# A change to a kernel

A Trainium2 kernel in raw Bass. Each change is traced through the code before it is run; then its result is given, and at the end why.

## The inputs

From the reference program:

~~~python
kernel_name = 'mk_seq_preln_d1_jaxref_r4_89ed1e'
_drawn_inputs = setup_inputs
def setup_inputs(seed: int=0):
    np.random.seed(seed)
    _w = jnp.asarray
    def _L0_attn_setup():
        import jax, jax.numpy as jnp
        import numpy as np
        ALPHA = 1.2
        A = 1.0
        BANDWIDTH = 1.0
        D_INTRINSIC = 2
        SPHERE_RADIUS = 1.0
        NUM_HEADS = 16
        HIDDEN = 256
        HEAD_DIM = HIDDEN // NUM_HEADS
        EPS = 1e-07
        def _l2norm(t):
            n = jnp.sqrt(jnp.sum(t * t, axis=-1, keepdims=True))
            return t / jnp.maximum(n, 1e-12)
        key = jax.random.key(seed)
        k1, k2, k3, k4, k5 = jax.random.split(key, 5)
        B, S = (2, 512)
        scale = 0.02
        return {'x': jax.random.normal(k1, (B, S, HIDDEN), dtype=jnp.float32), 'w_qkv': jax.random.normal(k2, (3 * HIDDEN, HIDDEN), dtype=jnp.float32) * scale, 'b_qkv': jnp.zeros((3 * HIDDEN,), dtype=jnp.float32), 'w_out': jax.random.normal(k3, (HIDDEN, HIDDEN), dtype=jnp.float32) * scale, 'b_out': jnp.zeros((HIDDEN,), dtype=jnp.float32)}
    _L0_attn_in = _L0_attn_setup()
    def _L0_ffn_setup():
        import jax, jax.numpy as jnp
        import numpy as np
        TOP_K = 2
        key = jax.random.key(seed)
        ks = jax.random.split(key, 8)
        B, S, D = (2, 512, 256)
        N_r, N_s = (16, 2)
        u = jax.random.normal(ks[0], (B, S, D), dtype=jnp.float32)
        centroids = jax.random.normal(ks[1], (N_r, D), dtype=jnp.float32)
        expert_biases = jnp.zeros((N_r,), dtype=jnp.float32)
        Wr = jax.random.normal(ks[2], (N_r, D, D), dtype=jnp.float32) * (1.0 / np.sqrt(D))
        br = jax.random.normal(ks[3], (N_r, D), dtype=jnp.float32) * 0.01
        Ws = jax.random.normal(ks[4], (N_s, D, D), dtype=jnp.float32) * (1.0 / np.sqrt(D))
        bs = jax.random.normal(ks[5], (N_s, D), dtype=jnp.float32) * 0.01
        return {'u': u, 'centroids': centroids, 'expert_biases': expert_biases, 'Wr': Wr, 'br': br, 'Ws': Ws, 'bs': bs}
    _L0_ffn_in = _L0_ffn_setup()
    _d = {'L0_attn_x': _L0_attn_in['x'], 'L0_attn_w_qkv': _L0_attn_in['w_qkv'], 'L0_attn_b_qkv': _L0_attn_in['b_qkv'], 'L0_attn_w_out': _L0_attn_in['w_out'], 'L0_attn_b_out': _L0_attn_in['b_out'], 'L0_ffn_centroids': _L0_ffn_in['centroids'], 'L0_ffn_expert_biases': _L0_ffn_in['expert_biases'], 'L0_ffn_Wr': _L0_ffn_in['Wr'], 'L0_ffn_br': _L0_ffn_in['br'], 'L0_ffn_Ws': _L0_ffn_in['Ws'], 'L0_ffn_bs': _L0_ffn_in['bs']}
    _x0 = _d['L0_attn_x']
    _d['L0_attn_x'] = jax.random.normal(jax.random.fold_in(jax.random.key(seed), 1), (2, 2048, 256), dtype=_x0.dtype)
    del _x0
    return _d
def setup_inputs(seed=0):
    import zlib
    import numpy as np
    out = dict(_drawn_inputs(seed))
    spreads = {'L0_attn_b_qkv': (0.0, 0.1),
     'L0_attn_b_out': (0.0, 0.1),
     'L0_ffn_expert_biases': (0.0, 0.8)}
    factors = {'L0_attn_w_qkv': 8.0, 'L0_ffn_br': 8.0, 'L0_ffn_bs': 8.0}
    for name, (base, spread) in spreads.items():
        noise = np.random.default_rng([zlib.crc32(name.encode()), seed]).standard_normal(out[name].shape)
        drawn = base * np.exp(spread * noise) if base else spread * noise
        out[name] = jnp.asarray(drawn.astype(out[name].dtype))
    for name, factor in factors.items():
        out[name] = (out[name] * factor).astype(out[name].dtype)
    return out
~~~

## The kernel

This version passes the check below. Parts that the changes do not touch are left out, as marked.

~~~python
import concourse.bass as bass
from concourse import mybir
from contextlib import ExitStack
def pre_ln_arccos_attention_moe_kernel(nc, x, w_qkv, b_qkv, w_out, b_out, centroids, expert_biases,
                                       Wr, br, Ws, bs, out):
    fp32 = mybir.dt.float32
    bf16 = mybir.dt.bfloat16
    ALU = mybir.AluOpType
    ACT = mybir.ActivationFunctionType
    AX = mybir.AxisListType
    B, S, D = x.shape
    P = 128
    HD = 16
    H = D // HD
    NH = B * H
    KT = S // P
    BT = KT // 2
    NB = 2 * NH
    KC = D // P
    NR = Wr.shape[0]
    NS = Ws.shape[0]
    G = 4
    NG = B * S // (G * P)
    GPB = NG // B
# ... lines 25 to 32 left out
    qk_parts = nc.dram_tensor("qk_parts", (2, 3, NH, HD, S), bf16, kind="Internal").ap()
    head_out = nc.dram_tensor("head_out", (NH, 4, 32, 512), fp32, kind="Internal").ap()
    row_scale = nc.dram_tensor("row_scale", (NH, 4, 512), fp32, kind="Internal").ap()
    NE = NR + 1
    NC = (NE + 1) // 2
    NX = NR + NS
    expert_w = nc.dram_tensor("expert_w", (NC, P, KC, 2 * D), fp32, kind="Internal").ap()
    ctx = ExitStack()
    with ctx:
        def sb(name, shape, dt):
            return ctx.enter_context(nc.sbuf_tensor(name, shape, dt))
        def pb(name, shape, dt):
            return ctx.enter_context(nc.psum_tensor(name, shape, dt))
        def sem(name):
            return ctx.enter_context(nc.semaphore(name))
        X = sb("X", [P, 2, BT, S], fp32)
        V = sb("V", [P, NH, KT, HD], fp32)
        cosc = sb("cosc", [P, 2, S], fp32)
        stacks = sb("stacks", [P, 2, 2, S], bf16)
        vp = sb("vp", [P, 4, 32], fp32)
        ncol = sb("ncol", [P, BT], fp32)
# ... lines 54 to 61 stand in the diff
        u2_t = sb("u2_t", [P, 2, KC, P], fp32)
        gate2 = sb("gate2", [P, 2, NX], fp32)
        gate2_t = sb("gate2_t", [NX, 2, P], fp32)
# ... lines 65 to 71 stand in the diff
        at = [0]
        def carve(dims, dt=fp32, parts=P):
            n = 1
            for d in dims:
                n *= d
            words = n if dt == fp32 else n // 2
            v = flat[0:parts, at[0]:at[0] + words]
            at[0] += words
            assert at[0] <= 2 * BT * S
            if dt != fp32:
                v = v.bitcast(dt)
            if len(dims) == 1:
                return v
            names = "abcd"[:len(dims)]
            return v.rearrange("p (" + " ".join(names) + ") -> p " + " ".join(names),
                               **{m: d for m, d in zip(names, dims)})
        psum = pb("psum", [P, 8, 512], fp32)
# ... lines 89 to 95 stand in the diff
        sq = [carve([2 * D]) for _ in range(2)]
        qn = [carve([2 * D]) for _ in range(2)]
        rest = [carve([2 * D]) for _ in range(2)]
        parts = [carve([3, 2 * D], bf16) for _ in range(4)]
        parts_t = [carve([12, GT], bf16) for _ in range(2)]
# ... lines 101 to 111 stand in the diff
        ssum = [carve([2 * H]) for _ in range(2)]
        norm = [carve([2 * H]) for _ in range(2)]
        rnorm = [carve([2 * H]) for _ in range(2)]
# ... lines 115 to 118 left out
        made = sem("made")
        w_in = sem("w_in")
        w_ps = sem("w_ps")
# ... lines 122 to 127 stand in the diff
        var_ok = sem("var_ok")
        sd_ok = sem("sd_ok")
# ... lines 130 to 142 left out
        pt0_ps = sem("pt0_ps")
        pt1_ps = sem("pt1_ps")
# ... lines 145 to 150 stand in the diff
            if not isinstance(value, int) or value > 0:
                engine.wait_ge(semaphore, value)
        held = sem("held")
        def hold(engine, semaphore, value):
            engine.wait_ge(semaphore, value)
            engine.sem_inc(held, 1)
        TURNS = NG // 2
        NT = NG * G
        def real(k, j):
            return not isinstance(k, int) or 0 <= 2 * G * k + j < NT
        def weight_piece(i):
# ... lines 162 to 170 left out
            return cen_t[:, :, :], bank[:, 0:KC * NR].rearrange("p (k n) -> p k n", k=KC)
        def on(stage, k, j):
            if real(k, j):
                stage(k, j)
        def slots(engine, slot):
            for j in range(2 * G):
                slot(0, j)
# ... lines 178 to 185 stand in the diff
                def load(g, m):
                    pool.dma_start(xin[m], x_rows[bass.ds(g * GT, GT), :].rearrange("(j p) d -> p j d", p=P)
                                   ).then_inc(x_in[m], 16)
                load(0, 0)
# ... lines 190 to 196 stand in the diff
                nc.gpsimd.memset(vp[:, :, :], 0.0).then_inc(made, 1)
                pool.wait_ge(made, 7)
                for m in (ident, identb):
                    nc.gpsimd.affine_select(out=m[:, :], in_=m[:, :], compare_op=ALU.not_equal, fill=1.0,
                                            base=0, pattern=[[-1, P]], channel_multiplier=1).then_inc(made, 1)
                nc.gpsimd.memset(vp[:, :, 17:18], 1.0).then_inc(made, 1)
                for e in range(NR):
                    nc.gpsimd.memset(order[:, e:e + 1], float(NR - e)).then_inc(made, 1)
                nc.gpsimd.memset(gate2[:, :, NR:NX], 1.0 / NS).then_inc(made, 1)
                with pool.Fori(1, TURNS) as k:
                    for m in range(2):
                        hold(pool, x_used, (2 * k + m - 1) * G)
                        load(2 * k + m, m)
# ... lines 210 to 223 stand in the diff
                    if wide == 2 * D:
                        sp.wait_ge(w_sb[1], 4 + c)
                    sp.dma_start(expert_w[c, :, :, 0:wide], stage[c % 2][:, :, 0:wide]).then_inc(we_out[c % 2], 16)
                def step(k, m):
                    hold(sp, pt0_ok, (2 * k + m) * G + G)
                    hold(sp, pt1_ok, (2 * k + m) * G + G)
                    for c in range(4):
                        for p in range(3):
                            dst = qk_parts[c // 2, p, bass.ds((k // (GPB // 2)) * H + c % 2 * 8, 8), :,
                                           bass.ds((k % (GPB // 2)) * 2 * GT + m * GT, GT)]
# ... lines 234 to 242 stand in the diff
            @block.scalar
            def _(act):
                for i in range(0, 8 + NE, 2):
# ... lines 246 to 248 left out
                    dst, src = weight_piece(i)
                    nc.scalar.activation(dst, src, ACT.Copy,
                                         scale=1.0 / NS if i == 5 + NE else 1.0).then_inc(w_sb[0], 1)
# ... lines 252 to 261 left out
                def squares(k, j):
# ... lines 263 to 265 left out
                    nc.scalar.activation(sq[j % 2], ps_qk[j % 2], ACT.Square).then_inc(sq_ok, 1)
# ... lines 267 to 270 left out
                def norms(k, j):
                    act.wait_ge(ss_ok, 2 * G * k + j + 1)
                    nc.scalar.activation(norm[j % 2], ssum[j % 2], ACT.Sqrt).then_inc(norm_ok, 1)
                def high(k, j):
# ... lines 275 to 277 left out
                    nc.scalar.activation(parts[j % 4][:, 0, :], qn[j % 2], ACT.Copy).then_inc(hi_ok, 1)
                def middle(k, j):
                    act.wait_ge(rest_ok, 2 * G * k + j + 1)
                    nc.scalar.activation(parts[j % 4][:, 1, :], rest[j % 2], ACT.Copy).then_inc(mid_ok, 1)
                def evacuate(k, j):
# ... lines 283 to 286 left out
                    q = j % G * P
                    nc.scalar.activation(parts_t[j // G % 2][:, 0:8, q:q + P],
# ... lines 289 to 300 stand in the diff
                copies(0, 0)
                slots(act, slot)
            @block.vector
            def _(dve):
                def statistics(k, m):
# ... lines 306 to 309 left out
                    hold(dve, dve_step, g * (G + 1) + G)
                    for j in range(G):
                        nc.vector.bn_aggr(mv[:, j, :], stats[:, j, :]).then_inc(var_ok, 1)
                def centre(k, m):
# ... lines 314 to 318 left out
                    for j in range(G):
                        nc.vector.tensor_scalar(xn[m % 2][:, j, :], xin[m % 2][:, j, :], mv[:, j, 0:1],
                                                rstd[:, j:j + 1], ALU.subtract, ALU.mult).then_inc(x_used, 1)
                def sums(k, j):
# ... lines 323 to 325 left out
                    nc.vector.reduce_sum(ssum[j % 2], sq[j % 2].rearrange("p (h d) -> p h d", d=HD),
                                         AX.X).then_inc(ss_ok, 1)
                def unit(k, j):
# ... lines 329 to 335 left out
                    nc.vector.tensor_tensor(qn[j % 2].rearrange("p (h d) -> p h d", d=HD),
                                            ps_qk[j % 2].rearrange("p (h d) -> p h d", d=HD),
                                            rnorm[j % 2].unsqueeze(2).broadcast_to([P, 2 * H, HD]),
                                            ALU.mult).then_inc(qn_ok, 1)
                def remainder(k, j):
# ... lines 341 to 343 left out
                    nc.vector.tensor_tensor(rest[j % 2], qn[j % 2], parts[j % 4][:, 0, :],
                                            ALU.subtract).then_inc(rest_ok, 1)
                def low(k, j):
                    dve.wait_ge(mid_ok, 2 * G * k + j + 1)
                    nc.vector.tensor_tensor(parts[j % 4][:, 2, :], rest[j % 2], parts[j % 4][:, 1, :],
                                            ALU.subtract).then_inc(low_ok, 1)
                def evacuate(k, j):
# ... lines 351 to 354 left out
                    nc.vector.tensor_copy(parts_t[j // G % 2][:, 8:12, q:q + P],
                                          ps_pt[1][:, 0:4 * P].rearrange("p (c n) -> p c n", c=4)
# ... lines 357 to 371 stand in the diff
                    if i >= 10 and i < 6 + NE:
                        dve.wait_ge(we_out[(i - 6) // 2 % 2], (i - 6) // 4 * 16)
                    dst, src = weight_piece(i)
                    nc.vector.tensor_copy(dst, src).then_inc(w_sb[1], 1)
                statistics(0, 0)
                centre(0, 0)
                slots(dve, slot)
# ... lines 379 to 390 stand in the diff
                            last = nc.tensor.transpose(banks[i % 2][:, kc * P:(kc + 1) * P],
                                                       w_nat[:, i, kc * P:(kc + 1) * P], ident[:, :])
                        elif i < 7 + NE:
                            nat = wr_nat[:, i - 6, :, :] if i < 6 + NR else ws_sum if i == 6 + NR else wo_nat
                            for oc in range(KC):
                                last = nc.tensor.transpose(banks[i % 2][:, (kc * KC + oc) * P:(kc * KC + oc + 1) * P],
                                                           nat[:, oc, kc * P:(kc + 1) * P], ident[:, :])
                        else:
# ... lines 399 to 404 stand in the diff
                    g = 2 * k + m
                    pe.wait_ge(x_used, g * G + G)
# ... lines 407 to 412 left out
                def project(k, j):
# ... lines 414 to 418 left out
                    q = j % G * P
                    for dst, a, b in ((ps_qk[j % 2], 0, 2 * D), (ps_v[j % 2], 2 * D, 3 * D)):
# ... lines 421 to 427 stand in the diff
                    pe.wait_ge(low_ok, t + 1)
                    for half, (ok, ps) in enumerate(((pt0_ok, pt0_ps), (pt1_ok, pt1_ps))):
                        wait(pe, ok, t)
                        for b in range(8 * half, 8 + 4 * half):
                            mm = nc.tensor.transpose(ps_pt[half][:, (b - 8 * half) * P:(b - 8 * half + 1) * P],
                                                     parts[j % 4][:, b // 4, b % 4 * P:(b % 4 + 1) * P],
                                                     identb[:, :])
                        mm.then_inc(ps, 1)
                def slot(k, j):
# ... lines 437 to 450 stand in the diff
        log_ok = sem("log_ok")
        recip_ok = sem("recip_ok")
        mult_ps = sem("mult_ps")
        mult_ok = sem("mult_ok")
        atan_ok = sem("atan_ok")
# ... lines 456 to 459 left out
        sum_ps = sem("sum_ps")
# ... lines 461 to 463 left out
        LAST = NB // 4 - 1
# ... lines 465 to 470 stand in the diff
        side_scale = room[:, 3584:4096].rearrange("p (c n) -> p c n", c=KC)
# ... lines 472 to 485 left out
        s_exp, s_eq, s_first, s_left = small(NR), small(NR), small(NR), small(NR)
# ... lines 487 to 506 left out
        side_e_ps = sem("side_e_ps")
# ... lines 508 to 513 stand in the diff
            for m in range(4):
                emit(0, m)
            with engine.Fori(1, SIDE) as k:
# ... lines 517 to 520 left out
            with engine.Fori(SIDE + 1, LAST) as k:
# ... lines 522 to 525 left out
        def has(k, m):
            return not (isinstance(k, int) and 4 * k + m >= NB)
# ... lines 528 to 546 stand in the diff
                    wide = D if c == NC - 1 else 2 * D
                    sp.dma_start(w_ring[c % 3][:, :, 0:wide], expert_w[c, :, :, 0:wide]).then_inc(side_w[c % 3], 16)
                def side_rows(k):
                    t2 = k - SIDE
                    if not isinstance(k, int) or k > SIDE:
                        hold(sp, side_u_ps, t2)
                        hold(sp, side_out, t2 * 16)
                    q = bass.ds((t2 % 2) * 2 * P, 2 * P)
                    for c in range(KC):
                        sp.dma_start(side_raw[:, c, :], head_out[c * 8:(c + 1) * 8, bass.ds(t2 // 2, 1), 0:HD, q].rearrange(
                            "h o r s -> (h o) r s")).then_inc(side_in, 16)
                        sp.dma_start(side_scale[:, c, :],
                                     row_scale[c * 8:(c + 1) * 8, bass.ds(t2 // 2, 1), q].broadcast_to(
                                         [8, HD, 2 * P])).then_inc(side_in, 16)
                    sp.dma_start(rows2[:, :, :], x_rows[bass.ds(t2 * 2 * P, 2 * P), :].rearrange(
                        "(j p) d -> p j d", p=P)).then_inc(side_in, 16)
                def side_before(k, m):
                    if m == 0 and isinstance(k, int) and k == SIDE:
                        sp.wait_ge(head_stored, H * 16)
                        for dst, r in ((side_den, HD), (side_nrow, HD + 1)):
# ... lines 567 to 576 left out
                def side_after(k, m):
# ... lines 578 to 580 left out
                    if m == 3:
                        for c in range(CH2 + 3, NC):
                            side_chunk(k, c)
                        if not (isinstance(k, int) and k == LAST):
                            for c in range(3):
                                side_chunk(k + 1, c)
                        hold(sp, side_e_ok, (k - SIDE + 1) * 2 * NE)
                        sp.dma_start(out_rows[bass.ds((k - SIDE) * 2 * P, 2 * P), :].rearrange(
                            "(j p) d -> p j d", p=P), rows2[:, :, :]).then_inc(side_out, 16)
                def emit(k, m, side=False):
# ... lines 591 to 600 stand in the diff
                        sp.dma_start(head_out[bass.ds(head, 1)].rearrange("o j r s -> (o j r) s"),
# ... lines 602 to 609 stand in the diff
            @block.tensor
            def _(pe):
                def cosines(dst, m, i, q0, n):
                    buf = m // 2 % 2
                    keys = (m % 2 * BT + i) * P
                    return nc.tensor.matmul(dst, stacks[:, 1, buf, keys:keys + P],
                                            stacks[:, 0, buf, q0:q0 + n], start=True, stop=True)
                def clip(k, m, i):
                    for j in range(4):
                        wait(pe, clip_ok, ((4 * k + m) * BT + i) * 4 + j - 1)
                        cosines(ps_clip[j % 2], m, i, j * 512, 512).then_inc(clip_ps, 1)
                def mult(k, m, i):
                    for j in range(4):
                        wait(pe, mult_ok, ((4 * k + m) * BT + i) * 4 + j - 1)
                        cosines(ps_mult[j % 2], m, i, j * 512, 512).then_inc(mult_ps, 1)
                def add(k, m, i):
                    t = (4 * k + m) * BT + i
# ... lines 627 to 629 left out
                    for j in range(4):
                        mm = nc.tensor.matmul(ps_sum[32 * j:32 * j + 32, :], vp[:, i % 4, :],
# ... lines 632 to 634 left out
                    mm.then_inc(sum_ps, 1)
                def side_chunks(k, a, b):
                    for c in range(a, b):
                        pe.wait_ge(side_w[c % 3], ((k - SIDE) * 3 + c // 3 + 1) * 16)
                        wide = D if c == NC - 1 else 2 * D
                        for h in range(2):
                            wait(pe, side_e_ok, (k - SIDE) * 2 * NE + (4 * c + 2 * h - 2 if c else h - 1))
                            dst = ps_side[h][:, 0:wide]
                            for kc in range(KC):
                                mm = nc.tensor.matmul(dst, u2_t[:, h, kc, :], w_ring[c % 3][:, kc, 0:wide],
                                                      start=(kc == 0), stop=(kc == KC - 1 and wide == 2 * D))
                            if wide == D:
                                mm = nc.tensor.matmul(dst, gate2_t[:, h, :], be_rows[:, :], start=False, stop=True)
                            mm.then_inc(side_e_ps, 1)
                def side_work(k, m):
                    t2 = k - SIDE
                    if m == 0:
                        pe.wait_ge(side_attn, t2 + 1)
                        for h in range(2):
                            dst = ps_misc[:, h * D:(h + 1) * D]
# ... lines 655 to 661 stand in the diff
                        for h in range(2):
                            for c in range(KC):
                                mm = nc.tensor.transpose(ps_misc[:, (h * KC + c) * P:(h * KC + c + 1) * P],
                                                         side_u[:, h, c * P:(c + 1) * P], ident[:, :])
                        mm.then_inc(side_u_ps, 1)
                        pe.wait_ge(side_ut, t2 + 1)
                        for h in range(2):
# ... lines 669 to 675 stand in the diff
                        for h in range(2):
                            mm = nc.tensor.transpose(ps_misc[0:NX, h * P:(h + 1) * P], gate2[:, h, :], ident[:, :])
                        mm.then_inc(side_g_ps, 1)
                        side_chunks(k, 0, CH2)
                    if m == 3:
                        pe.wait_ge(side_gt, t2 + 1)
                        side_chunks(k, CH2, NC)
                def emit(k, m, side=False):
                    if m % 2 == 0 and has(k, m + 2):
                        pe.wait_ge(stack_in, (2 * k + m // 2 + 2) * LOADS)
                    for i in range(BT // 2):
# ... lines 687 to 693 left out
                    if has(k, m + 1):
                        for i in range(BT):
# ... lines 696 to 701 left out
                pe.wait_ge(stack_in, 2 * LOADS)
# ... lines 703 to 709 left out
            def _(dve):
                def clip(k, m, i):
                    t = (4 * k + m) * BT + i
                    wait(dve, square_ok, t - 1)
                    for j in range(4):
                        dve.wait_ge(clip_ps, t * 4 + j + 1)
                        nc.vector.tensor_scalar(cosc[:, i % 2, j * 512:(j + 1) * 512], ps_clip[j % 2],
                                                -CLIP, CLIP, ALU.max, ALU.min).then_inc(clip_ok, 1)
                def mult(k, m, i):
# ... lines 719 to 721 left out
                    for j in range(4):
                        dve.wait_ge(mult_ps, t * 4 + j + 1)
                        part = X[:, m % 2, i, j * 512:(j + 1) * 512]
                        nc.vector.tensor_tensor(part, ps_mult[j % 2], part, ALU.mult).then_inc(mult_ok, 1)
                def values(k, m, i):
                    t = (4 * k + m) * BT + i
                    dve.wait_ge(score_ok, t + 1)
                    wait(dve, sum_ps, t - 3)
                    nc.vector.reciprocal(vp[:, i % 4, HD:HD + 1], ncol[:, i:i + 1]).then_inc(nc_ok, 1)
                    dve.wait_ge(nc_ok, t + 1)
                    nc.vector.tensor_scalar(vp[:, i % 4, 0:HD],
                                            V[:, bass.ds(2 * k + m // 2, 1), m % 2 * BT + i, :].rearrange(
                                                "p o d -> p (o d)"),
                                            vp[:, i % 4, HD:HD + 1], None, ALU.mult).then_inc(vp_ok, 1)
# ... lines 736 to 761 left out
                def side_normal(k):
# ... lines 763 to 768 left out
                    for h in range(2):
                        nc.vector.tensor_scalar(side_u[:, h, :], rows2[:, h, :], s_mean[:, h, 0:1],
                                                s_inv[:, h:h + 1], ALU.subtract, ALU.mult).then_inc(side_u_ok, 1)
# ... lines 772 to 779 left out
                    nc.vector.tensor_tensor(s_exp, logits, spread(s_top), ALU.subtract).then_inc(side_l_ok, 1)
                def spread(v):
                    return v.unsqueeze(2).broadcast_to([P, 2, NR])
                def side_choose(k):
# ... lines 784 to 798 left out
                    nc.vector.tensor_tensor(gate2[:, :, 0:NR], s_exp, s_first, ALU.mult).then_inc(side_gate, 1)
# ... lines 800 to 802 left out
                def side_gather(k, a, b):
                    t2 = k - SIDE
                    for c in range(a, b):
                        for h in range(2):
                            dve.wait_ge(side_e_ps, t2 * 2 * NC + 2 * c + h + 1)
# ... lines 808 to 826 left out
                def emit(k, m, side=False):
# ... lines 828 to 844 left out
                    if m % 2 == 1:
                        head = 2 * k + m // 2
                        dve.wait_ge(sum_ps, (head + 1) * KT)
                        wait(dve, head_stored, head * 16)
                        nc.vector.tensor_copy(evac[:, :], ps_sum).then_inc(sum_ok, 1)
                    if side:
# ... lines 851 to 853 left out
                        if m == 3 and isinstance(k, int) and k == SIDE:
                            assert steps[0] == SCALE_STEPS + PAIR_STEPS
                for i in range(BT):
                    clip(0, 0, i)
                for i in range(BT):
# ... lines 859 to 862 left out
            def _(pool):
                def square(k, m, i):
                    t = (4 * k + m) * BT + i
                    pool.wait_ge(clip_ok, t * 4 + 4)
                    wait(pool, sum_ps, t - 2 * BT + 1)
                    nc.gpsimd.tensor_tensor(X[:, m % 2, i, :], cosc[:, i % 2, :], cosc[:, i % 2, :],
                                            ALU.mult).then_inc(square_ok, 1)
                def emit(k, m, side=False):
# ... lines 871 to 879 stand in the diff
                def tiles(m, a, b):
                    return X[:, m % 2, a:b, :]
                def sines(k, m):
                    n = 4 * k + m
                    for i in range(2):
                        act.wait_ge(square_ok, n * BT + (i + 1) * 4)
                        own = tiles(m, 4 * i, 4 * i + 4)
                        nc.scalar.activation(own, own, ACT.Ln, bias=one_c, scale=-1.0).then_inc(log_ok, 1)
                    for a, b in zip(RECIP_STARTS, RECIP_STARTS[1:] + (BT,)):
# ... lines 889 to 891 left out
                    for i in range(4):
                        act.wait_ge(mult_ok, (n * BT + 2 * i + 2) * 4)
                        own = tiles(m, 2 * i, 2 * i + 2)
                        nc.scalar.activation(own, own, ACT.Arctan).then_inc(atan_ok, 1)
                def scores(k, m):
# ... lines 897 to 902 left out
                    for i in range(BT):
                        act.wait_ge(log2_ok, n * 2 + i // 4 + 1)
                        nc.scalar.activation(X[:, m % 2, i, :], X[:, m % 2, i, :], ACT.Exp, scale=POWER,
                                             accum_out=ncol[:, i:i + 1]).then_inc(score_ok, 1)
                def emit(k, m, side=False):
# ... lines 908 to 913 left out
                    if side and m == 2:
                        act.wait_ge(side_l_ok, k - SIDE + 1)
# ... lines 916 to 925 stand in the diff
        raw = carve([KC, GT])
        scale_b = carve([KC, GT])
# ... lines 928 to 931 left out
        acc = [carve([D]) for _ in range(2)]
        u_t = [carve([KC, P]) for _ in range(2)]
        gate = [carve([NX]) for _ in range(2)]
        gate_t = [carve([P], parts=NX) for _ in range(2)]
# ... lines 936 to 941 left out
        expd = carve([NR])
        esum = carve([1])
        resum = carve([1])
        prob = carve([NR])
        m1 = carve([1])
        t1 = carve([NR])
        w1 = carve([1])
        f1 = carve([NR])
        p2 = carve([NR])
        m2 = carve([1])
        t2 = carve([NR])
        w2 = carve([1])
        f2 = carve([NR])
# ... lines 955 to 961 stand in the diff
        scale_out = sem("scale_out")
# ... lines 963 to 973 left out
        l_ps = sem("l_ps")
# ... lines 975 to 983 left out
        def blocks(engine, emit):
            emit(0)
            with engine.Fori(1, GPB - 1) as k:
                emit(k)
            emit(GPB - 1)
        def final(k, j):
            return isinstance(k, int) and k == GPB - 1 and j == G - 1
        with nc.Block() as block:
            @block.gpsimd
            def _(pool):
                for g in gate:
                    nc.gpsimd.memset(g[:, NR:NX], 1.0 / NS).then_inc(t_made, 1)
            @block.sync
# ... lines 997 to 1004 stand in the diff
                def load_raw(k):
                    for c in range(KC):
                        heads = slice(H + c * 8, H + c * 8 + 8)
                        sp.dma_start(raw[:, c, :], head_out[heads, bass.ds(k, 1), 0:HD, :].rearrange(
                            "h o r s -> (h o) r s")).then_inc(raw_in, 16)
                        sp.dma_start(scale_b[:, c, :], row_scale[heads, bass.ds(k, 1), :].broadcast_to(
                            [8, HD, 512])).then_inc(raw_in, 16)
                def load_x(k):
                    sp.dma_start(xres, x_rows[bass.ds((k + GPB) * GT, GT), :].rearrange("(j p) d -> p j d", p=P)
                                 ).then_inc(xres_in, 16)
                def store(k, j):
                    hold(sp, e_ok, (k * G + j + 1) * NE)
                    sp.dma_start(out_rows[bass.ds(((k + GPB) * G + j) * P, P), :], acc[j % 2]).then_inc(rows_out, 16)
                    hold(sp, rows_out, (k * G + j + 1) * 16)
                def emit(k):
                    last = isinstance(k, int) and k == GPB - 1
                    if not last:
                        hold(sp, attn_ok, k * KC + KC)
                        load_raw(k + 1)
                    for j in range(G):
                        store(k, j)
                        if j == G - 2 and not last:
                            hold(sp, x1_ok, (k + 1) * G)
# ... lines 1028 to 1032 left out
            def _(pe):
                pe.wait_ge(t_in, NC * 16)
                pe.wait_ge(t_made, 2)
                def y(k, j):
                    t = k * G + j
                    if j == 0:
                        pe.wait_ge(attn_ok, k * KC + KC)
                    wait(pe, x1_ok, t)
# ... lines 1041 to 1047 stand in the diff
                    pe.wait_ge(u_ok, t + 1)
                    wait(pe, ut_ok, t)
                    for c in range(KC):
                        mm = nc.tensor.transpose(ps_u[:, c * P:(c + 1) * P], u[:, c * P:(c + 1) * P], ident[:, :])
                    mm.then_inc(u_ps, 1)
                def logits(k, j):
                    t = k * G + j
                    pe.wait_ge(ut_ok, t + 1)
# ... lines 1056 to 1062 stand in the diff
                    wait(pe, gt_ok, t)
                    nc.tensor.transpose(ps_g[0:NX, 0:P], gate[j % 2], ident[:, :]).then_inc(g_ps, 1)
                def experts(k, j, c):
                    wait(pe, e_ok, (k * G + j) * NE + (-3, -1, 0, 2, 4, 6, 8, 10, 12)[c])
                    wide = 2 * D if c < NR // 2 else D
                    dst = ps_e[c % 3][:, 0:wide]
                    for kc in range(KC):
                        mm = nc.tensor.matmul(dst, u_t[j % 2][:, kc, :], we_t[c][:, kc, :],
                                              start=(kc == 0), stop=(kc == KC - 1 and wide == 2 * D))
                    if wide == D:
                        pe.wait_ge(gt_ok, k * G + j + 1)
                        mm = nc.tensor.matmul(dst, gate_t[j % 2], be_rows[:, :], start=False, stop=True)
                    mm.then_inc(e_ps, 1)
# ... lines 1076 to 1099 left out
            def _(act):
# ... lines 1101 to 1109 left out
                def exps(k, j):
                    act.wait_ge(top_ok, k * G + j + 1)
                    nc.scalar.activation(expd, ps_l, ACT.Exp, bias=neg_top, accum_out=esum).then_inc(exp_ok, 1)
# ... lines 1113 to 1127 left out
            def _(dve):
# ... lines 1129 to 1145 left out
                def residual(k, j):
# ... lines 1147 to 1150 left out
                    nc.vector.tensor_tensor(x1, ps_y[:, 0:D], xres[:, j, :], ALU.add).then_inc(x1_ok, 1)
                    dve.wait_ge(x1_ok, t + 1)
                    link(nc.vector.bn_stats(stat, x1))
                    dve.sem_inc(held, 1)
                    nc.vector.bn_aggr(mean, stat).then_inc(var2_ok, 1)
                def centred(k, j):
# ... lines 1157 to 1160 left out
                    nc.vector.tensor_scalar(u, x1, mean[:, 0:1], rdev, ALU.subtract, ALU.mult).then_inc(u_ok, 1)
# ... lines 1162 to 1164 left out
                def highest(k, j):
                    dve.wait_ge(l_ps, k * G + j + 1)
                    link(nc.vector.reduce_max(top, ps_l, AX.X))
                    nc.vector.tensor_scalar(neg_top, top, -1.0, None, ALU.mult).then_inc(top_ok, 1)
                def choose(k, j):
# ... lines 1170 to 1183 left out
                    nc.vector.tensor_tensor(gate[j % 2][:, 0:NR], prob, f2, ALU.mult).then_inc(gate_ok, 1)
# ... lines 1185 to 1253 left out
~~~

## The check

Each version is built for the chip and then run in the instruction-level simulator with its race detector on. The run must end, and the outputs must be finite and agree with the reference within bounds. A version can fail by a data race, a semaphore race, a deadlock, NaN or inf, wrong values, a read of memory that it has not written, or a refusal by the build. The simulator fills memory that was never written with NaN and refuses most reads of bytes that still belong to an earlier tile.

## Change 1, to the kernel above

~~~diff
--- before.py
+++ after.py
@@ -54,8 +54,9 @@
         evac = sb("evac", [P, 512], fp32)
         wo_t = sb("wo_t", [P, KC, D], fp32)
         cen_t = sb("cen_t", [P, KC, NR], fp32)
-        bo_row = sb("bo_row", [1, D], fp32)
-        eb_row = sb("eb_row", [1, NR], fp32)
+        NBIAS = 4 * D + NR
+        bias3 = sb("bias3", [3, NBIAS], bf16)
+        ones3 = sb("ones3", [3, P], bf16)
         be_rows = sb("be_rows", [NX, D], fp32)
         order = sb("order", [P, NR], fp32)
         rows2 = sb("rows2", [P, 2, D], fp32)
@@ -65,7 +66,6 @@
         small2 = sb("small2", [P, 256], fp32)
         ident = sb("ident", [P, P], fp32)
         identb = sb("identb", [P, P], bf16)
-        ones = sb("ones", [1, P], fp32)
         consts = sb("consts", [P, 4], fp32)
         one_c, theta_c, eps_c = consts[:, 0:1], consts[:, 1:2], consts[:, 2:3]
         flat = X[:, :, :, :].rearrange("p a b c -> p (a b c)")
@@ -89,7 +89,8 @@
         banks = [psum[:, i, :] for i in range(8)]
         w_nat = carve([6, D])
         w_t = carve([KC, 3 * D])
-        bq_row = carve([3 * D], parts=1)
+        bias_row = carve([NBIAS], parts=1)
+        bias_part = [carve([NBIAS], bf16, parts=1) for _ in range(3)]
         xin = [carve([G, D]) for _ in range(2)]
         xn = [carve([G, D]) for _ in range(2)]
         xn_t = [carve([KC, GT]) for _ in range(2)]
@@ -101,11 +102,11 @@
         stats = carve([G, 6])
         mv = carve([G, 2])
         wr_nat = carve([NR, KC, D])
-        wo_nat = carve([KC, D])
-        cen_nat = carve([D], parts=NR)
+        cen_nat = evac[0:NR, 0:D]
         spare = cosc[:, :, :].rearrange("p a b -> p (a b)")
         ws_nat = spare[:, 0:NS * KC * D].rearrange("p (e c d) -> p e c d", e=NS, c=KC)
         ws_sum = spare[:, NS * KC * D:(NS + 1) * KC * D].rearrange("p (c d) -> p c d", c=KC)
+        wo_nat = spare[:, (NS + 1) * KC * D:(NS + 2) * KC * D].rearrange("p (c d) -> p c d", c=KC)
         stage = [spare[:, 2048 + 1024 * i:3072 + 1024 * i].rearrange("p (k n) -> p k n", k=KC) for i in range(2)]
         sd = carve([G])
         rstd = carve([G])
@@ -122,6 +123,9 @@
         w_sb = [sem(f"w_sb{i}") for i in range(2)]
         e_in = sem("e_in")
         ws_ok = sem("ws_ok")
+        b_in = sem("b_in")
+        bias_ok = sem("bias_ok")
+        b3_in = sem("b3_in")
         we_out = [sem(f"we_out{i}") for i in range(2)]
         x_in = [sem(f"x_in{m}") for m in range(2)]
         x_used = sem("x_used")
@@ -145,6 +149,7 @@
         pt0_ok = sem("pt0_ok")
         pt1_ok = sem("pt1_ok")
         parts_out = [sem(f"parts_out{m}") for m in range(2)]
+        stack_in = sem("stack_in")
         dve_step = sem("dve_step")
         un_step = sem("un_step")
         def wait(engine, semaphore, value):
@@ -178,8 +183,21 @@
             with engine.Fori(1, TURNS - 1) as k:
                 for j in range(2 * G):
                     slot(k, j)
-            for j in range(2 * G + 4):
+            for j in range(2 * G + 3):
                 slot(TURNS - 1, j)
+        def load_stacks(sp, k, h):
+            head, buf = 2 * k + h, h % 2
+            row = 0
+            for part, times in ((0, 3), (1, 3), (2, 2)):
+                for _ in range(times):
+                    sp.dma_start(stacks[row:row + HD, 0, buf, :],
+                                 qk_parts[0, part, bass.ds(head, 1), :, :].rearrange("o d s -> (o d) s")
+                                 ).then_inc(stack_in, 16)
+                    row += HD
+            for row, n in ((0, 3), (3, 3), (6, 2)):
+                sp.dma_start(stacks[row * HD:(row + n) * HD, 1, buf, :],
+                             qk_parts[1, 0:n, bass.ds(head, 1), :, :].rearrange("p o d s -> (p o) d s")
+                             ).then_inc(stack_in, 16)
         with nc.Block() as block:
             @block.gpsimd
             def _(pool):
@@ -190,7 +208,7 @@
                 load(1, 1)
                 nc.gpsimd.memset(ident[:, :], 0.0).then_inc(made, 1)
                 nc.gpsimd.memset(identb[:, :], 0.0).then_inc(made, 1)
-                nc.gpsimd.memset(ones[:, :], 1.0).then_inc(made, 1)
+                nc.gpsimd.memset(ones3[:, :], 1.0).then_inc(made, 1)
                 nc.gpsimd.memset(one_c, 1.0).then_inc(made, 1)
                 nc.gpsimd.memset(theta_c, 1.0 + PI / 2).then_inc(made, 1)
                 nc.gpsimd.memset(eps_c, LN_EPS).then_inc(made, 1)
@@ -210,14 +228,16 @@
             @block.sync
             def _(sp):
                 sp.dma_start(w_nat, w_qkv.rearrange("(c p) d -> p c d", p=P)).then_inc(w_in, 16)
-                sp.dma_start(bq_row, b_qkv.rearrange("(a n) -> a n", a=1)).then_inc(w_in, 16)
+                for a, b, src in ((0, 3 * D, b_qkv), (3 * D, 4 * D, b_out), (4 * D, NBIAS, expert_biases)):
+                    sp.dma_start(bias_row[:, a:b], src.rearrange("(a n) -> a n", a=1)).then_inc(b_in, 16)
                 for dst, src in ((ws_nat.rearrange("p e c d -> p (e c) d"), Ws.rearrange("e (c p) d -> p (e c) d", p=P)),
                                  (wr_nat.rearrange("p e c d -> p (e c) d"), Wr.rearrange("e (c p) d -> p (e c) d", p=P)),
                                  (wo_nat, w_out.rearrange("(c p) d -> p c d", p=P)), (cen_nat, centroids),
-                                 (bo_row[:, :], b_out.rearrange("(a n) -> a n", a=1)),
-                                 (eb_row[:, :], expert_biases.rearrange("(a n) -> a n", a=1)),
                                  (be_rows[0:NR, :], br), (be_rows[NR:NX, :], bs)):
                     sp.dma_start(dst, src).then_inc(e_in, 16)
+                sp.wait_ge(bias_ok, 5)
+                for i in range(3):
+                    sp.dma_start(bias3[i:i + 1, :], bias_part[i]).then_inc(b3_in, 16)
                 for c in range(NC):
                     wide = D if c == NC - 1 else 2 * D
                     sp.wait_ge(w_sb[0], 4 + c)
@@ -234,9 +254,13 @@
                             sp.dma_start(dst, parts_t[m][:, p * 4 + c, :]).then_inc(parts_out[m], 16)
                 for m in range(2):
                     step(0, m)
-                with sp.Fori(1, TURNS) as k:
+                with sp.Fori(1, TURNS - 1) as k:
                     for m in range(2):
                         step(k, m)
+                step(TURNS - 1, 0)
+                for h in range(2):
+                    load_stacks(sp, 0, h)
+                step(TURNS - 1, 1)
                 for m in range(2):
                     sp.wait_ge(parts_out[m], TURNS * 192)
                     sp.wait_ge(we_out[m], (NC + 1 - m) // 2 * 16)
@@ -289,12 +313,12 @@
                                          ps_pt[0].rearrange("p (c n) -> p c n", c=8), ACT.Copy).then_inc(pt0_ok, 1)
                 def slot(k, j):
                     on(squares, k, j)
+                    on(norms, k, j)
+                    on(high, k, j - 1)
+                    on(middle, k, j - 2)
+                    on(evacuate, k, j - 3)
                     if j % G == 0 and real(k, j + G):
                         deviations(k, j // G + 1)
-                    on(norms, k, j - 1)
-                    on(high, k, j - 2)
-                    on(middle, k, j - 3)
-                    on(evacuate, k, j - 4)
                     if j % G == 2 and real(k, j + G - 2):
                         copies(k, j // G + 1)
                 deviations(0, 0)
@@ -357,15 +381,22 @@
                                           ).then_inc(pt1_ok, 1)
                 def slot(k, j):
                     on(sums, k, j)
+                    on(unit, k, j)
+                    on(remainder, k, j - 1)
+                    on(low, k, j - 2)
+                    on(evacuate, k, j - 3)
                     if j % G == 0 and real(k, j + G):
                         statistics(k, j // G + 1)
-                    on(unit, k, j - 1)
-                    on(remainder, k, j - 2)
-                    on(low, k, j - 3)
                     if j % G == 1 and real(k, j + G - 1):
                         centre(k, j // G + 1)
-                    on(evacuate, k, j - 4)
-                dve.wait_ge(e_in, 8 * 16)
+                dve.wait_ge(b_in, 48)
+                for i in range(3):
+                    nc.vector.tensor_copy(bias_part[i], bias_row).then_inc(bias_ok, 1)
+                    dve.wait_ge(bias_ok, 2 * i + 1)
+                    if i < 2:
+                        nc.vector.tensor_tensor(bias_row, bias_row, bias_part[i], ALU.subtract).then_inc(bias_ok, 1)
+                        dve.wait_ge(bias_ok, 2 * i + 2)
+                dve.wait_ge(e_in, 6 * 16)
                 nc.vector.tensor_tensor(ws_sum, ws_nat[:, 0, :, :], ws_nat[:, 1, :, :], ALU.add).then_inc(ws_ok, 1)
                 for i in range(1, 8 + NE, 2):
                     dve.wait_ge(w_ps, i + 1)
@@ -379,12 +410,12 @@
             @block.tensor
             def _(pe):
                 pe.wait_ge(made, 11 + NR)
-                pe.wait_ge(w_in, 32)
+                pe.wait_ge(w_in, 16)
                 for i in range(8 + NE):
                     if i >= 2:
                         pe.wait_ge(w_sb[i % 2], i // 2)
                     if i == 6:
-                        pe.wait_ge(e_in, 8 * 16)
+                        pe.wait_ge(e_in, 6 * 16)
                         pe.wait_ge(ws_ok, 1)
                     for kc in range(KC):
                         if i < 6:
@@ -399,6 +430,7 @@
                             last = nc.tensor.transpose(banks[i % 2][:, kc * NR:(kc + 1) * NR],
                                                        cen_nat[:, kc * P:(kc + 1) * P], ident[0:NR, 0:NR])
                     last.then_inc(w_ps, 1)
+                pe.wait_ge(b3_in, 48)
                 pe.wait_ge(w_sb[0], (9 + NE) // 2)
                 pe.wait_ge(w_sb[1], (8 + NE) // 2)
                 def rows_t(k, m):
@@ -421,7 +453,7 @@
                         for c in range(KC):
                             nc.tensor.matmul(dst, xn_t[j // G][:, c, q:q + P], w_t[:, c, a:b],
                                              start=(c == 0), stop=False)
-                        mm = nc.tensor.matmul(dst, ones[0:1, :], bq_row[0:1, a:b], start=False, stop=True)
+                        mm = nc.tensor.matmul(dst, ones3[:, :], bias3[:, a:b], start=False, stop=True)
                     mm.then_inc(qk_ps, 1)
                 def parts_rows(k, j):
                     t = 2 * G * k + j
@@ -437,14 +469,13 @@
                     on(project, k, j)
                     if j % G == 2 and real(k, j + G - 2):
                         rows_t(k, j // G + 1)
-                    on(parts_rows, k, j - 4)
+                    on(parts_rows, k, j - 3)
                 rows_t(0, 0)
                 slots(pe, slot)
         nc.disable_value_cache = True
         ps_sum = banks[0]
         ps_clip = banks[1:3]
         ps_mult = banks[3:5]
-        stack_in = sem("stack_in")
         clip_ps = sem("clip_ps")
         clip_ok = sem("clip_ok")
         square_ok = sem("square_ok")
@@ -465,6 +496,9 @@
         SIDE = (LAST + 1) // 2
         assert B == 2 and LAST + 1 - SIDE == KT // 2
         room = V[:, 0:H, :, :].rearrange("p a b c -> p (a b c)")
+        at[0] = 0
+        we_t = [carve([KC, D if c == NC - 1 else 2 * D]) for c in range(NC)]
+        assert at[0] <= BT * S
         w_ring = [room[:, i * 1024:(i + 1) * 1024].rearrange("p (k n) -> p k n", k=KC) for i in range(3)]
         side_den, side_nrow, side_scl = (room[0:4 * H, i * 512:(i + 1) * 512] for i in range(3))
         side_raw = room[:, 3072:3584].rearrange("p (c n) -> p c n", c=KC)
@@ -508,6 +542,7 @@
         side_e_ok = sem("side_e_ok")
         side_out = sem("side_out")
         side_step = sem("side_step")
+        t_in = sem("t_in")
         BEFORE, AFTER = (4, 5), (6, 7)
         RECIP_STARTS = (0, 1, 2, 4, 6)
         def periods(engine, emit):
@@ -528,19 +563,6 @@
         with nc.Block() as block:
             @block.sync
             def _(sp):
-                def load(k, h):
-                    head, buf = 2 * k + h, h % 2
-                    row = 0
-                    for part, times in ((0, 3), (1, 3), (2, 2)):
-                        for _ in range(times):
-                            sp.dma_start(stacks[row:row + HD, 0, buf, :],
-                                         qk_parts[0, part, bass.ds(head, 1), :, :].rearrange("o d s -> (o d) s")
-                                         ).then_inc(stack_in, 16)
-                            row += HD
-                    for row, n in ((0, 3), (3, 3), (6, 2)):
-                        sp.dma_start(stacks[row * HD:(row + n) * HD, 1, buf, :],
-                                     qk_parts[1, 0:n, bass.ds(head, 1), :, :].rearrange("p o d s -> (p o) d s")
-                                     ).then_inc(stack_in, 16)
                 def side_chunk(k, c):
                     if c >= 3 or not isinstance(k, int) or k > SIDE:
                         hold(sp, side_e_ok, (k - SIDE) * 2 * NE + (4 * (c - 2) if c >= 3 else (-6, -2, 0)[c]))
@@ -591,10 +613,14 @@
                     n = 4 * k + m
                     if side:
                         side_before(k, m)
+                    if isinstance(k, int) and n == NB - 1:
+                        sp.wait_ge(sum_ps, (NB - 1) * BT)
+                        for c in range(NC):
+                            sp.dma_start(we_t[c], expert_w[c, :, :, 0:D if c == NC - 1 else 2 * D]).then_inc(t_in, 16)
                     if m % 2 == 0:
                         if has(k, m + 4):
                             hold(sp, mult_ok, (n + 2) * 4 * BT)
-                            load(k, m // 2 + 2)
+                            load_stacks(sp, k, m // 2 + 2)
                     else:
                         head = 2 * k + m // 2
                         hold(sp, sum_ok, head + 1)
@@ -602,8 +628,6 @@
                                      evac[:, :]).then_inc(head_stored, 16)
                     if side:
                         side_after(k, m)
-                load(0, 0)
-                load(0, 1)
                 periods(sp, emit)
                 sp.wait_ge(head_stored, NH * 16)
                 sp.wait_ge(side_out, KT // 2 * 16)
@@ -655,7 +679,7 @@
                             for c in range(KC):
                                 nc.tensor.matmul(dst, side_raw[:, c, h * P:(h + 1) * P], wo_t[:, c, :],
                                                  start=(c == 0), stop=False)
-                            mm = nc.tensor.matmul(dst, ones[0:1, :], bo_row[0:1, :], start=False, stop=True)
+                            mm = nc.tensor.matmul(dst, ones3[:, :], bias3[:, 3 * D:4 * D], start=False, stop=True)
                         mm.then_inc(side_y, 1)
                     if m == 1:
                         pe.wait_ge(side_u_ok, (t2 + 1) * 2)
@@ -669,7 +693,7 @@
                             dst = ps_misc[:, h * NR:(h + 1) * NR]
                             for c in range(KC):
                                 nc.tensor.matmul(dst, u2_t[:, h, c, :], cen_t[:, c, :], start=(c == 0), stop=False)
-                            mm = nc.tensor.matmul(dst, ones[0:1, :], eb_row[0:1, :], start=False, stop=True)
+                            mm = nc.tensor.matmul(dst, ones3[:, :], bias3[:, 4 * D:NBIAS], start=False, stop=True)
                         mm.then_inc(side_l_ps, 1)
                     if m == 2:
                         pe.wait_ge(side_gate, t2 + 1)
@@ -871,9 +895,9 @@
                     if has(k, m + 2):
                         for i in range(BT):
                             square(k, m + 2, i)
-                for m in range(2):
-                    for i in range(BT):
-                        square(0, m, i)
+                hold(pool, square_ok, BT)
+                for i in range(BT):
+                    square(0, 1, i)
                 periods(pool, emit)
             @block.scalar
             def _(act):
@@ -916,10 +940,12 @@
                         nc.scalar.activation(s_exp, s_exp, ACT.Exp).then_inc(side_exp, 1)
                     if has(k, m + 1):
                         sines(k, m + 1)
+                for i in range(BT):
+                    act.wait_ge(clip_ok, i * 4 + 4)
+                    nc.scalar.activation(X[:, 0, i, :], cosc[:, i % 2, :], ACT.Square).then_inc(square_ok, 1)
                 sines(0, 0)
                 periods(act, emit)
-        at[0] = 0
-        we_t = [carve([KC, D if c == NC - 1 else 2 * D]) for c in range(NC)]
+        at[0] = (KC * NC * 2 - KC) * D
         den = carve([512], parts=4 * H)
         nrow = carve([512], parts=4 * H)
         scl = carve([512], parts=4 * H)
@@ -955,7 +981,6 @@
         ps_e = banks[0:3]
         ps_y, ps_u, ps_l, ps_g = banks[3], banks[4], banks[5], banks[6]
         ps_l = ps_l[:, 0:NR]
-        t_in = sem("t_in")
         t_sums = sem("t_sums")
         t_made = sem("t_made")
         scale_ok = sem("scale_ok")
@@ -997,8 +1022,6 @@
             def _(sp):
                 for dst, r in ((den, HD), (nrow, HD + 1)):
                     sp.dma_start(dst, head_out[H:NH, :, r, :].rearrange("h j s -> (h j) s")).then_inc(t_sums, 16)
-                for c in range(NC):
-                    sp.dma_start(we_t[c], expert_w[c, :, :, 0:D if c == NC - 1 else 2 * D]).then_inc(t_in, 16)
                 sp.wait_ge(scale_ok, 1)
                 sp.dma_start(row_scale[H:NH, :, :].rearrange("h j s -> (h j) s"), scl).then_inc(scale_out, 16)
                 sp.wait_ge(scale_out, 16)
@@ -1041,7 +1064,7 @@
                     for c in range(KC):
                         nc.tensor.matmul(ps_y[:, 0:D], attn[:, c, j * P:(j + 1) * P], wo_t[:, c, :],
                                          start=(c == 0), stop=False)
-                    nc.tensor.matmul(ps_y[:, 0:D], ones[0:1, :], bo_row[0:1, :], start=False,
+                    nc.tensor.matmul(ps_y[:, 0:D], ones3[:, :], bias3[:, 3 * D:4 * D], start=False,
                                      stop=True).then_inc(y_ps, 1)
                 def u_rows(k, j):
                     t = k * G + j
@@ -1056,7 +1079,7 @@
                     wait(pe, exp_ok, t)
                     for c in range(KC):
                         nc.tensor.matmul(ps_l, u_t[j % 2][:, c, :], cen_t[:, c, :], start=(c == 0), stop=False)
-                    nc.tensor.matmul(ps_l, ones[0:1, :], eb_row[0:1, :], start=False, stop=True).then_inc(l_ps, 1)
+                    nc.tensor.matmul(ps_l, ones3[:, :], bias3[:, 4 * D:NBIAS], start=False, stop=True).then_inc(l_ps, 1)
                 def gates(k, j):
                     t = k * G + j
                     pe.wait_ge(gate_ok, t + 1)
~~~

### Trace

1. Hunks in order.
 - SBUF: `bo_row`, `eb_row`, `ones` go; `bias3` [3, 1040] bf16 and `ones3` [3, 128] bf16 come.
 - Carves: `bq_row` becomes `bias_row` plus three `bias_part`; `cen_nat` moves into `evac`, `wo_nat` into `cosc`.
 - Semaphores `b_in`, `bias_ok`, `b3_in` are new; `stack_in` and `t_in` are declared earlier.
 - The `slots` tail shrinks to `2 * G + 3`; `load_stacks` becomes shared.
 - Pool: memset of `ones3`. SP: bias loads, six `e_in` loads, `bias3` stores, first stack loads before the last `step`.
 - ACT, DVE and PE `slot`: later stages move one slot earlier; `statistics` and `deviations` move to the end.
 - DVE: bias split. PE: new wait values; four bias matmuls change operands.
 - Block 2: `we_t` carved at 0 and loaded at `n == NB - 1`; the squares of tile 0 go from Pool to ACT.
 - Block 3: `at[0]` is set to a constant; the `we_t` loads are removed.

2. Carve space, limit 32768 words (BT=8, S=2048). `w_nat` and `w_t` 3072, bias 1040+3*520=2600, `xin`, `xn`, `xn_t` 6144, `sq`, `qn`, `rest` 3072, `parts` 3072, `parts_t` 6144, `stats` and `mv` 32, `wr_nat` 8192, `sd` and `rstd` 8, sums and norms 192. The total is 32528, with 240 left. Lines 115 to 118 are left out; the printed carves fit.

3. SBUF bytes per partition: `X` 131072, `V` 32768, `cosc` 16384, `stacks` 16384, `vp` 512, `ncol` 32, `evac` 2048, `wo_t` 2048, `cen_t` 128, `bias3` 2080, `ones3` 256, `be_rows` 1024, `order` 64, `rows2` 2048, `u2_t` 2048, `gate2` 144, `gate2_t` 1024, `small2` 1024, `ident` 512, `identb` 256, `consts` 16. The sum is 211872. The Trainium skill's SBUF page leaves about 208 KiB after the descriptor scratch. It fits by about 1,000 bytes, more than a few roundings to 32 bytes would take.

4. Is the bias split ordered? `dve.wait_ge(b_in, 48)` covers three loads. Trip 0: copy gives `bias_ok` 1, wait 1, subtract gives 2, wait 2. Trip 1: 3 and 4. Trip 2: copy gives 5. SP waits for 5, then stores three bf16 rows, with no cast. PE does `wait_ge(b3_in, 48)` before any projection, and its later matmuls follow on the same engine. Three bf16 remainders carry about 24 bits, so the values hold. Ranges are 0:768, 768:1024, 1024:1040, matching `bias3[:, a:b]`, `3 * D:4 * D` and `4 * D:NBIAS`.

5. Are the matmuls legal? `ones3[:, :]` and `bias3` are both bf16 on partitions 0 to 2, at most 512 columns, into fp32 PSUM with `start=False`. `made` still counts 7+2+1+16+1=27=11+NR, so `ones3` is written first. Legal and initialised.

6. Moved staging. `cosc`: `ws_nat` 0:1024, `ws_sum` 1024:1536, `wo_nat` 1536:2048, `stage` from 2048. `cen_nat` fits `evac`, whose first other printed use is in block 2. Loads on `e_in`: `Ws`, `Wr`, `w_out`, `centroids`, `br`, `bs`, six, as both waits ask. `w_in` has one load and its visible wait asks 16. Does SP waiting for `bias_ok` 5 close a cycle? DVE needs only `b_in` for it, issued earlier by SP. No cycle.

7. Pipeline shift, for slot j. ACT: squares j, norms j, high j-1, middle j-2, evacuate j-3. DVE: sums j, unit j, remainder j-1, low j-2, evacuate j-3. PE: project j, parts_rows j-3. norms j needs sums j, and unit j needs norms j; that ping-pong runs forward. remainder j-1 needs high j-1, which needs unit j-1 of the previous slot. low j-2 needs middle j-2, which needs remainder j-2 from the previous slot. parts_rows j-3 needs low j-3 from slot j-1. No wait points forward.

8. Reuse under the shift. norms j overwrites `norm[j % 2]`, read in unit j-2; its wait `ss_ok` j+1 comes from sums j, which DVE runs after unit j-2, and the Trainium skill calls that queue strict FIFO. Does FIFO alone show completion? unit j-2 ends in `qn_ok`, which high j-2 needs in ACT slot j-1, before norms j. Closed by semaphore. `qn[j % 2]`: unit j follows remainder j-2 (slot j-1), which waited for high j-2. `parts[j % 4]`: high j runs in slot j+1; ACT evacuate j-4, in slot j-1, drains the transpose's `pt0_ps`. Negative j inside the loop gives j=-3: `parts[1]`, half 1, q=128, the same as j=5. The tail of 11 slots ends with evacuate of j=7, tile 31 of 32.

9. `statistics` and `deviations` at the end of slot 0: ACT waits there for DVE's slot 0, which needs earlier ACT work, PE and Pool's load of `xin`. `centre` at the end of slot 1 precedes PE's `rows_t` in slot 2. No cycle appears.

10. Early stack loads: are heads 0 and 1 fully in DRAM? They are written by `step` of k=0 and 1 (GPB//2=2); k=2 and 3 write heads 16 to 31. SP issues the loads after `hold(sp, pt0_ok, 28)`, so ACT has evacuated groups 0 to 6. Group 5 rewrote `parts_t[1]`, last stored by group 3, and group 6 rewrote `parts_t[0]`, last stored by group 4. The waits on `parts_out` are in left-out lines 283 to 286; such a rewrite needs them, and with them groups 0 to 3 have landed. The DMA page warns that queue order alone would not do, and this path does not rest on it. The stores of steps 6 and 7 touch other heads. `stacks` has no user in block 1, and PE waits `2 * LOADS` before reading.

11. Squares on ACT: trip i waits `clip_ok` 4i+4 and writes `X[:, 0, i, :]`. DVE clip i=2 waits `square_ok` 1. Can Pool's increments be mistaken for ACT's? `hold(pool, square_ok, BT)` holds Pool until all 8 have come, so counts 1 to 8 are ACT's and 9 onward Pool's. Ln waits for 4 and 8 from its own engine. Pool at t=15 has `sum_ps` value 0, skipped.

12. `we_t`: 8*1024+512=8704 words, inside half 0 of `X` (16384). n=63 uses half 1. `sp.wait_ge(sum_ps, 504)` means every add up to n=62 has finished, so half 0 has no reader left and no tile 64 follows. SP already waits there for `sum_ok` 32, which needs `sum_ps` 512, so the weaker wait adds no deadlock. `expert_w` was drained through `we_out`. Block 3 restarts at (36-2)*256=8704, beyond the loads possibly still in flight, and PE waits `t_in` 144=9*16.

13. Weighing: the riskiest access is the early `load_stacks` read of `qk_parts`, closed by `hold(sp, pt0_ok, ...)` of group 6 through the rewrite of `parts_t`, with part of that chain unprinted. The `we_t` write over `X` is closed by `sp.wait_ge(sum_ps, (NB - 1) * BT)`. No fault follows from the printed lines; the forecast is a pass.

Verdict before the run: it passes the check (chance of passing: 88 in 100).

### Result

The version passed the check.

## Why change 1 passed

A near version failed with a semaphore race:

~~~text
SemaphoreRace: Pool (I-27196) increments semaphore 142:square_ok from 1 to 2 and is not ordered after DVE (I-13540)'s wait for it >= 1, which can be met by Pool (I-27194) (incremented it to 1) and also by this update: on hardware the wait may pass after either.
~~~

From that version to this one:

~~~diff
--- before.py
+++ after.py
@@ -480,5 +480,4 @@
         clip_ok = sem("clip_ok")
         square_ok = sem("square_ok")
-        first_ok = sem("first_ok")
         log_ok = sem("log_ok")
         recip_ok = sem("recip_ok")
@@ -897,11 +896,7 @@
                         for i in range(BT):
                             square(k, m + 2, i)
-                for m in range(2):
-                    for i in range(BT):
-                        if m == 0 and i % 2 == 1:
-                            pool.wait_ge(first_ok, i // 2 + 1)
-                            pool.sem_inc(square_ok, 1)
-                        else:
-                            square(0, m, i)
+                hold(pool, square_ok, BT)
+                for i in range(BT):
+                    square(0, 1, i)
                 periods(pool, emit)
             @block.scalar
@@ -946,7 +941,7 @@
                     if has(k, m + 1):
                         sines(k, m + 1)
-                for i in range(1, BT, 2):
+                for i in range(BT):
                     act.wait_ge(clip_ok, i * 4 + 4)
-                    nc.scalar.activation(X[:, 0, i, :], cosc[:, i % 2, :], ACT.Square).then_inc(first_ok, 1)
+                    nc.scalar.activation(X[:, 0, i, :], cosc[:, i % 2, :], ACT.Square).then_inc(square_ok, 1)
                 sines(0, 0)
                 periods(act, emit)
~~~

The easiest place to break was `square_ok`, since the squares of tile 0 moved from Pool to ACT while Pool still makes those of tile 1. The passing version gives counts 1 to 8 to ACT's `nc.scalar.activation(X[:, 0, i, :], ...)` alone. `hold(pool, square_ok, BT)` keeps Pool from adding any count until all 8 have come. Each `wait(dve, square_ok, t - 1)` of DVE for a count up to 8 can then be met only by increments attached to one engine's compute instructions.

In the near version Pool made both kinds of increment for tile 0: `square(0, m, i)`, attached to the compute instruction, and for odd i a bare `pool.sem_inc(square_ok, 1)` after `first_ok`. The message names Pool I-27194 (0 to 1), Pool I-27196 (1 to 2) and DVE's wait for at least 1. By Pool's program order these are the square of i=0 and the bare increment for i=1. The bare increment followed ACT's square, not Pool's own square of i=0, so it could arrive first and release DVE, which then overwrites `cosc[:, 0, :]` for i=2 while Pool may still read it. The message rests on the rule: an update that can also meet a wait must be ordered after it, or after the increments that the wait counted. The PSUM page supports it: a sequencer instruction waits for dispatch of earlier work, not completion.

On a chip. No chip run of this version is shown, and a pass in the simulator leaves that open.

The trace in hindsight. The forecast was right. Step 11 decided it: "counts 1 to 8 are ACT's and 9 onward Pool's", closed by `hold(pool, square_ok, BT)`. Step 13 still ranked the early `load_stacks` read as riskiest and did not name the handover that the near version shows failing. Step 1 miscounts: five bias matmuls change operands, not four (one in `project`, two in `side_work`, one each in `y` and `logits` of block 3). The miscount does not touch the forecast.

Recounted: the carves give 32528 words, the SBUF sum 211872 bytes, `we_t` 8704 words, `made` 27, `t_in` 144.

Step 10 rested on lines 283 to 286 for the `parts_out` wait, and step 2 on the unprinted lines 115 to 118. The pass settles both for the simulator: the kernel was built, and no race was reported on `qk_parts`.

To carry over. When part of a semaphore's increments moves to another engine, check that any increment that can also meet a wait is ordered after that wait, or after the increments that the wait counted, and that a bare sequencer increment cannot overtake an earlier compute instruction's increment that such a wait counts.
